# A change to a kernel

A Trainium2 kernel in raw Bass for eight cores. Each change is traced through the code before it is run; then its result is given, and at the end why.

## The inputs

From the reference program:

~~~python
kernel_name = 'mk_seq_postln_d2_jaxref_r8_812db2'
~~~

The reference program's inputs, by name, type and shape, before any split over the cores:

~~~text
L0_attn_x: float32 [4, 512, 512]
L0_attn_wq: float32 [512, 4096]
L0_attn_wk: float32 [512, 1024]
L0_attn_wv: float32 [512, 1024]
L0_attn_wo: float32 [4096, 512]
L0_ffn_w12: float32 [1024, 512]
L0_ffn_b12: float32 [1024]
L0_ffn_w3: float32 [512, 512]
L0_ffn_b3: float32 [512]
L1_attn_w_attn: float32 [512, 1536]
L1_attn_b_attn: float32 [1536]
L1_attn_w_proj: float32 [512, 512]
L1_attn_b_proj: float32 [512]
L1_ffn_w12: float32 [1024, 512]
L1_ffn_b12: float32 [1024]
L1_ffn_w3: float32 [512, 512]
L1_ffn_b3: float32 [512]
~~~

## The kernel

This version passes the check below. Parts that the changes do not touch are left out, as marked.

~~~python
import numpy as np
import concourse.bass as bass
from concourse import mybir
from contextlib import ExitStack
P = 128
CORES = 8
BATCH, SEQ, HID = 4, 512, 512
SHARE = CORES // BATCH
TT = SEQ // P
HC = HID // P
GROUPS, QH, HD = 8, 4, 128
L0_SCALE = float(HD) ** -0.5
# ... lines 13 to 24 left out
LOADS = [("kv0", "kv0", 1024), ("q0", "q0", 2048), ("kv1", "kv1", 1024), ("q1", "q1", 2048), ("o0", "o0", 2048)]
for _g in range(2, GROUPS):
    LOADS += [(f"kv{_g}", f"kv{_g % 2}", 1024), (f"q{_g}", f"q{_g % 2}", 2048),
              (f"o{_g - 1}", f"o{(_g - 1) % 2}", 2048)]
LOADS += [("up0a", "q0", 2048), ("o7", "o1", 2048), ("up0b", "q1", 2048), ("down0", "o0", 2048),
          ("key1", "kv", 2048), ("value1", "o1", 2048), ("query1", "q0", 2048), ("up1a", "q1", 2048),
          ("proj1", "o0", 2048), ("up1b", "o1", 2048), ("down1", "kv", 2048)]
SLOPES = ((2.0 ** (-2.0 ** (-(np.log2(H1) - 3)))) ** np.arange(1, H1 + 1, dtype=np.float32)).astype(np.float32)
LOAD_NO = {name: m for m, (name, _, _) in enumerate(LOADS)}
EARLY = 2
FIRST_FILL, LN_FILL = 20, 24
Q0_STAGE = ((0, 512), (1, 512), (0, 0), (1, 0))
SLOT = {name: slot for name, slot, _ in LOADS}
def build(nc, x, xT, weights, b12, b12_rows, battn, bias_rows, rope, mask0, rel, ident, headscale, out):
    f32, f32r, i32 = mybir.dt.float32, mybir.dt.float32r, mybir.dt.int32
    ALU, ACT = mybir.AluOpType, mybir.ActivationFunctionType
    ctx = ExitStack()
    with ctx:
        def sb(name, shape, dt=f32):
            return ctx.enter_context(nc.sbuf_tensor(name, shape, dt))
        def sem(name):
            return ctx.enter_context(nc.semaphore(name))
        stage = sb("stage", [P, 2, 1024])
        w_h = {s: sb(f"w{s}_h", [P, HC * 512], f32r) for s in ("q0", "q1", "o0", "o1", "kv")}
        w_l = {s: sb(f"w{s}_l", [P, HC * 512], f32r) for s in ("q0", "q1", "o0", "o1", "kv")}
        xn = sb("xn", [P, TT, HID])
        xT_h = sb("xT_h", [P, HC, SEQ], f32r)
        xT_l = sb("xT_l", [P, HC, SEQ], f32r)
        k_hl = sb("k_hl", [P, 2, 2, SEQ], f32r)
        q_hl = sb("q_hl", [P, 2, 2, SEQ], f32r)
        v_hl = sb("v_hl", [P, 2, 2, TT, P], f32r)
        with nc.sbuf_tensor("pT_hl", [P, 2, 2, 7 * P], f32r) as pT_hl:
            pass
        v_pad = sb("v_pad", [P, TT, HID // PR * 3 * D1])
        v_pad_rest = sb("v_pad_rest", [P, 2 * 2 * 7 * P - TT * HID // PR * 3 * D1])
        ring = sb("ring", [P, 4, 512])
        aT_h = sb("aT_h", [P, 4, SEQ], f32r)
        aT_l = sb("aT_l", [P, 4, SEQ], f32r)
        probs_all = sb("probs", [P, 2048])
        work = sb("work", [P, 5, 512])
        tables = sb("tables", [P, 3 * SEQ])
        rel_t = sb("rel_t", [P, ROW])
        ident_t = sb("ident_t", [P, P])
        headscale_t = sb("headscale_t", [P, CH, 2])
        bias_t = sb("bias_t", [P, HID])
        b12_t = sb("b12_t", [P, 8])
        hb12_t = sb("hb12_t", [P, 8])
        battn_t = sb("battn_t", [P, 8])
        negmax = sb("negmax", [P, 8])
        negmax1 = sb("negmax1", [P, 12])
        sums = sb("sums", [P, 8])
        recips = sb("recips", [P, 8])
# ... lines 77 to 82 stand in the diff
        q_h, q_l = q_hl[:, 0], q_hl[:, 1]
        pT_h, pT_l = pT_hl[:, 0], pT_hl[:, 1]
        x_raw = probs_all[:, :].rearrange("p (c s) -> p c s", c=HC)
        probs = probs_all[:, 0:1024].rearrange("p (a i k) -> p a i k", a=2, k=P)
        pT_raw = ring[:, :, :].rearrange("p a k -> p (a k)").rearrange("p (a j d k) -> p a j d k", a=2, d=2, k=P)
        cos_t, sin_t = tables[:, 0:SEQ], tables[:, SEQ:2 * SEQ]
        masks_t = tables[:, 2 * SEQ:2 * SEQ + 3 * P]
        older_t, same_T, older_T = (masks_t[:, a:a + P] for a in (0, P, 2 * P))
        bv_row, q_raw = tables[:, 0:HID], tuple(tables[:, a:a + OWN] for a in (HID, HID + OWN))
        recip_rows = tables[:, HID + 2 * OWN:HID + 3 * OWN].rearrange("p (i h d) -> p i h d", i=2, d=D1)
        work_all = work[:, :, :].rearrange("p a k -> p (a k)")
        probs_ring = [probs_all[:, 512 * a:512 * a + 512] for a in range(4)] + [ring[:, a, :] for a in (0, 1)]
        pT_ring = [work[:, a, :] for a in range(4)] + [ring[:, a, :] for a in (2, 3)]
        recipT, out1T = work[:, 4, 0:OWN], work[:, 4, OWN:2 * OWN]
        brows = stage[:, 0, :].rearrange("p (s f) -> p s f", s=2)
        gates = probs_all[:, :].rearrange("p (i s f) -> p i s f", i=2, s=2)
        tanhs = work_all[:, 0:2 * HID].rearrange("p (i s f) -> p i s f", i=2, s=2)
        k1_h, k1_l = (b[:, :, :, :].rearrange("p l b k -> p (l b) k") for b in (k_hl, q_hl))
        q1_h = v_hl[:, :, :, :, :].rearrange("p l b (e t) d -> p (l b) e (t d)", e=2)
        q1_l = (aT_h, aT_l)
        bank = [ctx.enter_context(nc.psum_tensor(f"bank{i}", [P, 512], f32)) for i in range(8)]
        A, S, T, O = bank[0:2], bank[2:4], bank[4:6], bank[6:8]
        S_pair = [b[:, :].rearrange("p (i d k) -> p i d k", i=2, d=2) for b in S]
        SC = bank[2], bank[3], bank[0], bank[1]
        s_ident = sem("identity_loaded")
        s_zeros = sem("zeros_ready")
        s_rope = sem("rotary_loaded")
        s_mask = sem("mask_loaded")
        s_const = sem("constants_loaded")
        s_rel = sem("distances_loaded")
        s_hb = sem("halved_bias_ready")
        s_x = sem("x_loaded")
        s_xraw = [sem(f"x_transposed_loaded{c}") for c in range(HC)]
        s_x0_h = sem("x_transposed_high_done")
        s_x0 = sem("x_transposed_ready")
        s_stage = [sem(f"stage_full{i}") for i in range(2)]
        s_high = sem("weights_high_done")
        s_high0 = sem("first_weights_high_done")
        s_q0raw = [sem(f"first_query_weights_loaded{h}") for h in range(QH)]
        s_q0 = sem("first_head_query_weights_split")
        s_split = [sem(f"weights_split{i}") for i in range(2)]
        s_bias = sem("bias_row_loaded")
        s_bv = sem("value_bias_row_loaded")
        s_biased = sem("residual_biased")
        s_store = sem("out_stored")
        s_ln = sem("layernorm_done")
        s_tr = sem("xT_bank_full")
        s_tr_h = sem("xT_high_done")
        s_xT = sem("xT_ready")
        s_a = [sem(f"proj_bank_full{i}") for i in range(2)]
# ... lines 133 to 165 left out
        s_down = sem("ffn_down_bank_full")
        s_added = sem("ffn_down_added")
        s1_own = sem("own_tokens_gathered")
        s1_vproj = sem("l1_value_bank_full")
        s1_v = sem("l1_values_ready")
        s1_kproj = sem("l1_key_bank_full")
        s1_kh = sem("l1_k_high_done")
        s1_k = sem("l1_k_ready")
        s1_qproj = sem("l1_query_bank_full")
        s1_qraw = sem("l1_q_copied")
        s1_qh = sem("l1_q_high_done")
        s1_q = sem("l1_q_ready")
        s1_s = sem("l1_scores_full")
        s1_zero = sem("l1_value_gaps_zeroed")
        s1_masked = sem("l1_scores_masked")
        s1_exp = sem("l1_exp_done")
        s1_t = sem("l1_transposes_full")
        s1_pT = [sem(f"l1_pT_copied{i}") for i in range(2)]
        s1_pv = sem("l1_quad_pv_done")
        s1_recip = sem("l1_reciprocals_ready")
        s1_rows = sem("l1_reciprocal_rows_ready")
        s1_rowsT = sem("l1_reciprocal_bank_full")
        s1_recipT = sem("l1_reciprocals_transposed")
        s1_out = sem("l1_out_normalised")
        s1_aT_h = sem("l1_aT_high_done")
        s1_aT = sem("l1_aT_ready")
        s1_pr = sem("l1_proj_full")
        s_rows = sem("up_bias_rows_loaded")
        s2_tr = sem("own_xT_bank_full")
        s2_tr_h = sem("own_xT_high_done")
        s2_xT = sem("own_xT_ready")
        s2_up = sem("own_up_bank_full")
        s2_add = sem("own_up_biased")
        s2_tanh = sem("own_tanh_done")
        s2_g = sem("own_gated")
        s2_gtr = sem("own_gated_bank_full")
        s2_g_h = sem("own_gated_high_done")
        s2_gT = sem("own_gated_ready")
        s2_down = sem("own_down_bank_full")
        c_dve = sem("vector_chain")
        s_seen = {e: sem(f"wait_passed_{e}") for e in ("dve", "pool")}
        N_ROPE, N_CONST = 2, 3
        LAST = GROUPS - 1
        HALF_TILES = ((0, 1), (2, 3))
        OWN_TILES = (0, 2)
        LN_TILES = (*HALF_TILES, *HALF_TILES, (0,), (2,), OWN_TILES)
        LN_DONE = (0, 2, 4, 6, 8, 9, 10)
        TRANSPOSES = ((0, (0, 1), 0), (1, (2, 3), 256), (2, (0, 1), 0), (3, (2, 3), 256))
        FFNS = ((1, 0, (0, 1)), (2, 256, (2, 3)))
        V_BANK = (0, 1, 6, 7)
        K_BANK, Q_BANK1 = (bank[2], bank[3], bank[0], bank[1]), (T[0], T[1], O[0], O[1])
        PROJ_BANK = (O[0], bank[0])
        XT_BANK, UP_BANK, GT_BANK, DOWN_BANK = ((bank[3], O[0]), T), bank[1:3], ((bank[3], bank[0]), T), O
        def after(eng, s, count):
            if count > 0:
                eng.wait_ge(s, count)
        def word(ap):
            return ap.bitcast(f32)
        def slot_of(name):
            slot = SLOT[name]
            return ("kv", 1024 if slot == "kv1" else 0) if slot.startswith("kv") else (slot, 0)
        def split_parts(name, i):
            key, off = slot_of(name)
            half = LOADS[LOAD_NO[name]][2] // 2
            return key, slice(off + i * half, off + (i + 1) * half), stage[:, i, 0:half]
        def stage_no(name, i):
            return LOAD_NO[name] - (LOAD_NO[name] > LOAD_NO["q0"])
        def q0_parts(h):
            i, at = Q0_STAGE[h]
            return slice(h * HC * P, (h + 1) * HC * P), stage[:, i, at:at + HC * P]
        def bank_uses(b, n):
            if n == 0:
                return 0
            return 3 * n - 1 if b else max(2, 3 * n - 2)
        def q_at(n, h):
            if n == 0:
                return ((1, 0), (0, 0), (1, 1), (0, 1))[h]
            return ((1, 0), (1, 1), (0, 2 - (n == 1)), (1, 2))[h]
        def q_done(n, h):
            b, use = q_at(n, h)
            return bank_uses(b, n) + use + 1
        def v_done(n):
            return bank_uses(0, n) + 1 + (n > 1)
        T_USE = (0, 2, 3, 4)
        def t_at(n, h):
            u = 5 * n + (1 if h is None else T_USE[h])
            return u % 2, u // 2
        def slope(H):
            return float(SLOPES[H])
        UNITS = 3 * H1 // 2
        QUADS, DUOS = UNITS // 4, UNITS // 2
        RING = 6
        def heads_of(u):
            quad, r = divmod(u, 4)
            c, kind = divmod(quad, 3)
            H = c * HPC + 2 * r
            if kind == 0:
                return [(H + e, 0, slice(e * XK, (e + 1) * XK)) for e in range(2)]
            return [(H + kind - 1, 1, slice(0, YK))]
        def outs_of(c):
            return (slice(0, OWN),) if c < CH - 1 else (slice(0, P), slice(P, OWN))
        def quad_of(c, i):
            return 3 * c + (2 if c < CH - 1 or i == 1 else 0)
        def out_no(c, i):
            return c + i
        block = ctx.enter_context(nc.Block())
        @block.sync
        def _(sp):
            def load_half(name, i):
                m = LOAD_NO[name]
                cols = LOADS[m][2] // 2
                after(sp, s_split[i], m)
                sp.dma_start(stage[:, i, 0:cols], weights[name][:, i * cols:(i + 1) * cols]).then_inc(s_stage[i], 16)
# ... lines 279 to 286 left out
            def load_q0(h):
                _, raw = q0_parts(h)
                sp.dma_start(raw, weights["q0"][:, h * HC * P:(h + 1) * HC * P]).then_inc(s_q0raw[h], 16)
            load_half("kv0", 0)
            for c in range(HC):
# ... lines 292 to 306 left out
            sp.dma_start(xn[:, :, :], x).then_inc(s_x, 16)
# ... lines 308 to 311 left out
            for name, _, _ in LOADS[4:LOAD_NO["value1"] + 1]:
# ... lines 313 to 321 left out
            load("down1")
            sp.wait_ge(s_split[0], len(LOADS))
            sp.dma_start(stage[:, 0, :], b12_rows).then_inc(s_rows, 16)
            for i, t in enumerate(OWN_TILES):
                sp.wait_ge(s_ln, LN_DONE[-1] + i + 1)
                sp.dma_start(out[:, i, :], xn[:, t, :]).then_inc(s_store, 16)
            sp.wait_ge(s_store, 2 * 16)
        @block.gpsimd
        def _(pool):
            highs = [0]
            def split_part(key, part, src):
                pool.sem_inc(s_seen["pool"], 1)
                for a in range(part.start, part.stop, 256):
                    piece, raw = slice(a, a + 256), src[:, a - part.start:a - part.start + 256]
                    highs[0] += 1
                    nc.gpsimd.tensor_copy(w_h[key][:, piece], raw).then_inc(s_high, 1)
                    pool.wait_ge(s_high, highs[0])
                    last = nc.gpsimd.tensor_tensor(w_l[key][:, piece], raw, word(w_h[key][:, piece]), ALU.subtract)
# ... lines 340 to 346 left out
            def add_bias(k, transposed, tiles):
                pool.wait_ge(s_bias, 16 * k + 16)
                pool.wait_ge(s_tr, transposed)
                for t in tiles:
                    nc.gpsimd.tensor_tensor(xn[:, t, :], xn[:, t, :], bias_t[:, :], ALU.add).then_inc(s_biased, 1)
            def add_own_bias(i):
# ... lines 353 to 355 left out
                nc.gpsimd.tensor_tensor(xn[:, t, :], xn[:, t, :], bias_t[:, :], ALU.add).then_inc(s_biased, 1)
# ... lines 357 to 361 left out
            for name, _, _ in LOADS[EARLY:LOAD_NO["query1"]]:
# ... lines 363 to 397 left out
            split("down1")
            for c in range(CH - 1):
# ... lines 400 to 404 left out
                nc.gpsimd.tensor_copy(aT_h[:, c, 0:OWN], out1T).then_inc(s1_aT_h, 1)
                pool.wait_ge(s1_aT_h, c + 1)
                nc.gpsimd.tensor_tensor(aT_l[:, c, 0:OWN], out1T, word(aT_h[:, c, 0:OWN]), ALU.subtract).then_inc(s1_aT, 1)
            pool.wait_ge(s_bias, 48)
            for i, t in enumerate(OWN_TILES):
                pool.wait_ge(s2_tr, 2 * i + 2)
                nc.gpsimd.tensor_tensor(xn[:, t, :], xn[:, t, :], bias_t[:, :], ALU.add).then_inc(s_biased, 1)
        def three(out_ap, ah, al, bh, bl, first=True, last=True, skip=False):
            nc.tensor.matmul(out_ap, ah, bh, start=first, stop=False, skip_group_check=skip)
            nc.tensor.matmul(out_ap, ah, bl, start=False, stop=False, skip_group_check=skip)
            return nc.tensor.matmul(out_ap, al, bh, start=False, stop=last, skip_group_check=skip)
        def project(out_ap, name, width, col, moving, each=None, chunks=range(HC)):
            key, off = slot_of(name)
            for c in chunks:
# ... lines 419 to 421 left out
                last = three(out_ap, w_h[key][:, a:a + P], w_l[key][:, a:a + P],
                             moving(xT_h, c), moving(xT_l, c), c == 0, c == HC - 1)
# ... lines 424 to 428 left out
        def down(out_ap, name, lo, chunks=range(4)):
            key, _ = slot_of(name)
            for c in chunks:
                last = three(out_ap, aT_h[:, c, lo:lo + P], aT_l[:, c, lo:lo + P],
                             w_h[key][:, c * 512:(c + 1) * 512], w_l[key][:, c * 512:(c + 1) * 512],
                             c == 0, c == 3)
            return last
        def k_bank(n):
            return O[1] if n < 2 else A[0]
        def v_bank(n):
            return O[0] if n == 0 else A[0]
        @block.tensor
        def _(pe):
# ... lines 442 to 446 left out
            def transpose_x(ev):
                ln, tiles, _ = TRANSPOSES[ev]
                after(pe, s_xT, 2 * ev)
                if ev == 0:
                    pe.wait_ge(s_pT_raw, QH * GROUPS)
                    for _ in range(LN_FILL):
                        nc.tensor.transpose(T[0][:, 0:P], ident_t[:, :], ident_t[:, :])
                for i, t in enumerate(tiles):
                    pe.wait_ge(s_ln, LN_DONE[ln] + i + 1)
                    for c in range(HC):
                        at = (c % 2) * 256 + i * P
                        last = nc.tensor.transpose(T[c // 2][:, at:at + P], xn[:, t, c * P:(c + 1) * P], ident_t[:, :])
# ... lines 459 to 465 left out
            def project_early(out_ap, name, width, moving, ev):
                w, _ = slot_of(name)
                for c in range(HC):
                    if c % 2 == 0:
                        pe.wait_ge(s_tr_h, 2 * ev + c // 2 + 1)
                    a = slice(c * width, c * width + P)
                    nc.tensor.matmul(out_ap, w_h[w][:, a], moving(xT_h, c), start=c == 0, stop=False)
                    nc.tensor.matmul(out_ap, w_l[w][:, a], moving(xT_h, c), start=False, stop=False)
                for c in range(HC):
                    xT_chunk(ev)(c)
                    nc.tensor.matmul(out_ap, w_h[w][:, c * width:c * width + P], moving(xT_l, c), start=False,
                                     stop=c == HC - 1)
            def l0_step(n):
# ... lines 479 to 490 left out
                def v(n):
# ... lines 492 to 494 left out
                    project(v_bank(n)[:, :], f"kv{n}", P, HC * P, all_tokens).then_inc(s_a[0] if n else s_kv0, 1)
                def q(n, h):
# ... lines 497 to 502 left out
                    project(A[b][:, :], f"q{n}", P, h * HC * P, all_tokens).then_inc(s_a[b], 1)
                def scores(h):
# ... lines 505 to 507 left out
                    for i in range(TT):
# ... lines 509 to 512 left out
                        last = three(S[i // 2][:, (i % 2) * 256 + lo:(i % 2) * 256 + 256],
# ... lines 514 to 541 left out
                def pv(n, h):
# ... lines 543 to 549 left out
                    for j in range(TT):
                        w = 2 * P if j < 3 else P
                        seg = slice(j * 2 * P, j * 2 * P + w)
                        last = three(O[b][:, j * P:j * P + w], v_hl[:, p, 0, j, :], v_hl[:, p, 1, j, :],
                                     pT_h[:, h % 2, seg], pT_l[:, h % 2, seg], j == 0, j == 3, skip=True)
                    last.then_inc(s_o[b], 1)
                def wo_tile(t):
# ... lines 557 to 561 left out
                    if t == 0:
                        down(O[b][:, :], f"o{n1}", 0, range(3))
                        pe.wait_ge(s_aT, 4 * n1 + 4)
                        down(O[b][:, :], f"o{n1}", 0, (3,)).then_inc(s_o[b], 1)
                    else:
                        down(O[b][:, :], f"o{n1}", t * P).then_inc(s_o[b], 1)
                def wo_last(t, chunks):
                    for c in chunks:
                        if t == 0:
                            pe.wait_ge(s_aT, 4 * n1 + c + 1)
                        last = down(bank[t][:, :], f"o{n1}", t * P, (c,))
                    if chunks[-1] == HC - 1:
# ... lines 574 to 641 left out
            def ffn_up(f, ms):
                needed, lo, _ = FFNS[f]
                def tokens(part, c):
                    return part[:, c, lo:lo + 256]
                for m in ms:
# ... lines 647 to 650 left out
                    if m == 0:
                        project_early(bank[m][:, 0:256], name, 512, tokens, needed - 1)
                    else:
                        project(bank[m][:, 0:256], name, 512, (m % 2) * P, tokens)
                    project(bank[m][:, 256:512], name, 512, 256 + (m % 2) * P, tokens).then_inc(s_up, 1)
            def ffn_down(f, chunks):
                _, lo, _ = FFNS[f]
# ... lines 658 to 660 left out
                for c in chunks:
                    pe.wait_ge(s_gT, 4 * f + c + 1)
                    for i in range(2):
                        last = down(O[i][:, :], "down0", lo + i * P, (c,))
                        if c == 3:
                            last.then_inc(s_down, 1)
            def l1_values(t):
                if t == 0:
                    weights_ready("value1")
                for c in range(HC):
                    if t == 0:
                        xT_chunk(2)(c)
                    last = three(bank[V_BANK[t]][:, :], xT_h[:, c, t * P:(t + 1) * P], xT_l[:, c, t * P:(t + 1) * P],
                                 w_h["o1"][:, c * 512:(c + 1) * 512], w_l["o1"][:, c * 512:(c + 1) * 512],
                                 c == 0, c == HC - 1)
                last.then_inc(s1_vproj, 1)
            def l1_keys(c, half):
                if half == 0:
# ... lines 679 to 682 left out
                tokens = slice(half * 256, half * 256 + 256)
                last = project(K_BANK[c][:, tokens], "key1", 512, c * P, lambda part, k: part[:, k, tokens],
                               xT_chunk(3) if half else None)
                if half:
# ... lines 687 to 694 left out
            def l1_scores(n):
# ... lines 696 to 699 left out
                for i in range(len(heads_of(4 * n))):
                    for term in range(3):
                        for u in range(4 * n, 4 * n + 4):
                            H, which, cols = heads_of(u)[i]
                            rows, own = slice(u % 4 * PR, (u % 4 + 1) * PR), slice(which * P, (which + 1) * P)
                            low_q = q1_l[H % 2][rows, c, OWN + own.start:OWN + own.stop]
                            last = nc.tensor.matmul(
                                SC[u % 4][:, cols], low_q if term == 2 else q1_h[rows, c, H % 2, own],
# ... lines 708 to 719 left out
            def l1_pv(n):
# ... lines 721 to 733 left out
                out_ap = O[c % 2]
                blocks = [(e, j) for e in range(2) for j in range(2)] if kind == 0 else [(kind - 1, j) for j in range(4)]
                own = slice(0, P) if kind == 0 else slice(P, OWN)
# ... lines 737 to 745 left out
            def l1_recip_transposes(c, i):
                pe.wait_ge(s1_rows, out_no(c, i) + 1)
                for t in range(2) if c < CH - 1 else (i,):
                    last = nc.tensor.transpose(O[c % 2][:, OWN + t * P:OWN + (t + 1) * P],
# ... lines 750 to 759 left out
                        pe.wait_ge(s1_aT, CH + i)
                    last = down(PROJ_BANK[i][:, :], "proj1", i * P, (c,))
                if chunks[-1] == CH - 1:
                    last.then_inc(s1_pr, 1)
            def own_transposes(i):
                pe.wait_ge(s_ln, LN_DONE[4 + i] + 1)
                if i == 1:
                    for b in range(2):
                        pe.wait_ge(s1_pT[b], UNITS // 2)
                else:
                    pe.wait_ge(s1_masked, UNITS)
                for c in range(HC):
                    last = nc.tensor.transpose(XT_BANK[i][c // 2][:, c % 2 * P:(c % 2 + 1) * P],
                                               xn[:, OWN_TILES[i], c * P:(c + 1) * P], ident_t[:, :])
                    if c % 2:
                        last.then_inc(s2_tr, 1)
            def own_up(i, half, parts=(0, 1)):
                name = f"up1{'ab'[half]}"
                key, _ = slot_of(name)
                if i == 0 and parts[0] == 0:
                    weights_ready(name)
                    pe.wait_ge(s1_masked, UNITS)
                after(pe, s2_add, (half + 1) * i)
                out_ap, tokens = UP_BANK[half][:, :], slice(i * P, (i + 1) * P)
                for c, part in [(c, part) for part in parts for c in range(HC)]:
                    weights = slice(c * 512, (c + 1) * 512)
                    if c % 2 == 0:
                        pe.wait_ge((s2_tr_h, s2_xT)[part], 2 * i + c // 2 + 1)
                    if part == 0:
                        nc.tensor.matmul(out_ap, xT_h[:, c, tokens], w_h[key][:, weights], start=c == 0, stop=False)
                        nc.tensor.matmul(out_ap, xT_h[:, c, tokens], w_l[key][:, weights], start=False, stop=False)
                    else:
                        last = nc.tensor.matmul(out_ap, xT_l[:, c, tokens], w_h[key][:, weights], start=False,
                                                stop=c == HC - 1)
                if 1 in parts:
                    last.then_inc(s2_up, 1)
            def own_gated_transposes(i, half):
                pe.wait_ge(s2_g, 2 * i + half + 1)
                pe.wait_ge(s2_xT, 2 * i + 2)
                for k in range(2):
                    last = nc.tensor.transpose(GT_BANK[i][half][:, k * P:(k + 1) * P], gates[:, i, half, k * P:(k + 1) * P],
                                               ident_t[:, :])
                last.then_inc(s2_gtr, 1)
            def own_down(i, chunks):
                if i == chunks[0] == 0:
                    weights_ready("down1")
                pe.wait_ge(s1_out, CH + 1)
                for c in chunks:
                    if c % 2 == 0:
                        pe.wait_ge(s2_gT, 2 * i + c // 2 + 1)
# ... lines 810 to 815 stand in the diff
            for n in range(GROUPS + 1):
                l0_step(n)
            transpose_x(0)
            ffn_up(0, range(3))
            transpose_x(1)
            ffn_up(0, (3,))
            ffn_up(1, (0, 1))
            ffn_down(0, range(4))
            ffn_up(1, (2, 3))
            ffn_down(1, range(2))
            transpose_x(2)
            ffn_down(1, range(2, 4))
            l1_values(0)
            l1_values(1)
            l1_keys(0, 0)
            l1_keys(1, 0)
            transpose_x(3)
            l1_keys(2, 0)
            l1_keys(3, 0)
            l1_keys(0, 1)
            l1_keys(1, 1)
            l1_queries(0)
            l1_keys(2, 1)
            l1_keys(3, 1)
            l1_scores(0)
            l1_queries(1)
            l1_values(2)
            l1_values(3)
            for n in range(QUADS):
                if n + 1 < QUADS:
                    l1_scores(n + 1)
                l1_transposes(4 * n)
                l1_transposes(4 * n + 1)
                if n > 0:
                    l1_pv(n - 1)
                    if n % 3 == 0:
                        l1_recip_transposes(n // 3 - 1, 0)
                    if n == QUADS - 2:
                        l1_recip_transposes(CH - 1, 0)
                if n < 2:
                    l1_queries(n + 2)
                l1_transposes(4 * n + 2)
                l1_transposes(4 * n + 3)
            l1_proj(0, range(CH))
            l1_pv(QUADS - 1)
            l1_recip_transposes(CH - 1, 1)
            l1_proj(1, range(CH - 1))
            own_transposes(0)
            l1_proj(1, (CH - 1,))
            own_up(0, 0)
            own_up(0, 1, (0,))
            own_transposes(1)
            own_up(0, 1, (1,))
            own_up(1, 0)
            own_gated_transposes(0, 0)
            own_gated_transposes(0, 1)
            own_up(1, 1)
            own_down(0, range(2))
# ... lines 874 to 880 stand in the diff
                return nc.scalar.activation(dst, src, ACT.Copy)
            def transpose_x(ev):
                lo = TRANSPOSES[ev][2]
                for b in range(2):
                    act.wait_ge(s_tr, 2 * ev + b + 1)
                    copy(xT_h[:, 2 * b:2 * b + 2, lo:lo + 256], T[b][:, :].rearrange("p (c s) -> p c s", c=2)) \
                        .then_inc(s_tr_h, 1)
            def l0_step(n):
                front, back = n < GROUPS, n > 0
                n1, p = n - 1, n % 2
                def swap(n, item):
                    b, full = (0, bank_uses(0, n) + 1) if item == 0 else (q_at(n, item - 1)[0], q_done(n, item - 1))
                    sbuf = item % 2
                    sidx = (3 * n + item // 2) if sbuf == 0 else (2 * n + item // 2)
                    src = k_bank(n) if item == 0 else A[b]
                    if item == 0 and n < 2:
                        act.wait_ge(s_kv0, 1 + 2 * n)
                    else:
                        act.wait_ge(s_a[b], full)
                    after(act, s_swap_free[sbuf], sidx)
                    copy(work[0:64, sbuf, :], src[64:128, :])
                    copy(work[64:128, sbuf, :], src[0:64, :]).then_inc(s_swap[sbuf], 1)
                def high(n, item):
                    dst = k_h[:, n % 2, :] if item == 0 else q_h[:, (item - 1) % 2, :]
                    act.wait_ge(s_rot, 5 * n + item + 1)
                    copy(dst, work[:, 2 + item % 2, :]).then_inc(s_rot_h, 1)
                def v_copy():
                    if n == 0:
                        act.wait_ge(s_kv0, 2)
                    else:
                        act.wait_ge(s_a[0], v_done(n))
                    copy(work[:, 4, :], v_bank(n)[:, :]).then_inc(s_vT, 1)
                    if n > 0:
                        act.wait_ge(s_vT, n + 1)
                        act.sem_inc(s_a_free[0], 1)
                def exps(h):
                    for i in range(TT):
                        act.wait_ge(s_masked, 8 * n + 2 * h + i // 2 + 1)
                        col = (h % 2) * 4 + i
                        nc.scalar.activation(probs[:, h % 2, i, :], S_pair[i // 2][:, i % 2, 1, :], ACT.Exp,
                                             bias=negmax[:, col:col + 1], scale=1.0,
                                             accum_out=sums[:, col:col + 1]).then_inc(s_exp, 1)
                def scale_probs(n, h):
                    act.wait_ge(s_recip, 4 * n + h + 1)
                    c0 = (h % 2) * 4
                    for i in range(TT):
                        pr = probs[:, h % 2, i, :]
                        last = nc.scalar.activation(pr, pr, ACT.Copy, scale=recips[:, c0 + i:c0 + i + 1])
                    last.then_inc(s_p, 1)
                def pT_high(n, h):
# ... lines 931 to 937 left out
                def aT_high(n, h):
                    act.wait_ge(s_o[h % 2], 4 * n + h // 2 + 1)
                    copy(aT_h[:, h, :], O[h % 2][:, :]).then_inc(s_aT_h, 1)
# ... lines 941 to 1007 left out
            def ffn_tanh(f, m):
                act.wait_ge(s_up, 4 * f + m + 1)
                after(act, s_g, 4 * f + m - 1)
                nc.scalar.activation(work[:, m % 2, 0:256], bank[m][:, 0:256], ACT.Tanh, scale=0.5,
                                     bias=hb12_t[:, m:m + 1]).then_inc(s_tanh, 1)
            def gated_high(f, m):
                lo = FFNS[f][1]
                act.wait_ge(s_g, 4 * f + m + 1)
                copy(aT_h[:, m, lo:lo + 256], work[:, 2 + m % 2, 0:256]).then_inc(s_g_h, 1)
            def gather_own(i):
                act.wait_ge(s_tr, 2 * (2 + i) + 2)
                t = OWN_TILES[i]
                copy(xn[64:P, t, :], xn[0:64, t + 1, :]).then_inc(s1_own, 1)
# ... lines 1021 to 1033 left out
            def l1_exp(u):
                act.wait_ge(s1_masked, u + 1)
                for H, which, cols in heads_of(u):
                    nm = (u % RING) * 2 + H % 2
                    pr = probs_ring[u % RING][:, cols]
# ... lines 1039 to 1050 left out
            def l1_recipT(c, i):
                cols = outs_of(c)[i]
                act.wait_ge(s1_rowsT, out_no(c, i) + 1)
                after(act, s1_out, out_no(c, i))
                copy(recipT[:, cols], O[c % 2][:, OWN + cols.start:OWN + cols.stop]).then_inc(s1_recipT, 1)
            def l1_aT_high(c, i):
                cols = outs_of(c)[i]
                act.wait_ge(s1_out, out_no(c, i) + 1)
                copy(aT_h[:, c, cols], out1T[:, cols]).then_inc(s1_aT_h, 1)
# ... lines 1060 to 1064 left out
            def own_tanh(i, half):
                act.wait_ge(s2_add, 2 * i + half + 1)
                nc.scalar.activation(tanhs[:, i, half, :], gates[:, i, half, 0:256], ACT.Tanh,
                                     scale=0.5).then_inc(s2_tanh, 1)
            def own_gated_high(i, half):
                act.wait_ge(s2_gtr, 2 * i + half + 1)
                copy(aT_h[:, 2 * half:2 * half + 2, i * P:(i + 1) * P],
                     GT_BANK[i][half][:, 0:256].rearrange("p (c s) -> p c s", c=2)).then_inc(s2_g_h, 1)
            def first_weights_high(name, i):
                key, part, src = split_parts(name, i)
                act.wait_ge(s_stage[i], 16 * LOAD_NO[name] + 16)
                copy(w_h[key][:, part], src).then_inc(s_high0, 1)
            def first_queries_high(h):
                part, raw = q0_parts(h)
                act.wait_ge(s_q0raw[h], 16)
                copy(w_h["q0"][:, part], raw).then_inc(s_high0, 1)
# ... lines 1081 to 1084 left out
            for c in range(HC):
# ... lines 1086 to 1153 left out
        def _(dve):
            count = [0]
            def link(ins):
                count[0] += 1
                ins.then_inc(c_dve, 1)
                dve.wait_ge(c_dve, count[0])
            nc.vector.memset(work[:, 2, 0:P], 0.0).then_inc(s_zeros, 1)
            link(nc.vector.memset(S[0][:, 0:P], -BIG))
# ... lines 1162 to 1169 left out
            def l0_step(n):
                front, back = n < GROUPS, n > 0
                n1, p = n - 1, n % 2
                def rotate(n, item):
# ... lines 1174 to 1185 left out
                    link(nc.vector.tensor_tensor(work[:, sbuf, :], work[:, sbuf, :], sin_t, ALU.mult))
                    nc.vector.tensor_tensor(rot, rot, work[:, sbuf, :], ALU.add).then_inc(s_rot, 1)
# ... lines 1188 to 1233 left out
                def aT_low(n, h):
                    dve.wait_ge(s_aT_h, 4 * n + h + 1)
                    low(aT_l[:, h, :], O[h % 2][:, :], aT_h[:, h, :]).then_inc(s_aT, 1)
                    dve.wait_ge(s_aT, 4 * n + h + 1)
                    dve.sem_inc(s_o_free[h % 2], 1)
                def accumulate(t):
                    if n1 == 0 and t == 0:
                        dve.wait_ge(s_x, 16)
                    if n1 == LAST:
                        dve.wait_ge(s_wo_last, t + 1)
                        nc.vector.tensor_tensor(xn[:, t, :], bank[t][:, :], xn[:, t, :], ALU.add).then_inc(s_whole, 1)
                        return
                    dve.wait_ge(s_o[t % 2], 4 * n1 + 3 + t // 2)
                    nc.vector.tensor_tensor(xn[:, t, :], O[t % 2][:, :], xn[:, t, :], ALU.add) \
# ... lines 1248 to 1334 left out
            def ln_tile_stats(k, t):
                link(nc.vector.bn_stats(stats[:, k, :], xn[:, t, :]))
                link(nc.vector.bn_aggr(meanvar[:, k, :], stats[:, k, :]))
            def ln_stats(ln):
                for i, t in enumerate(LN_TILES[ln]):
                    ln_tile_stats(ln_slot(ln, i), t)
            def ln_slot(ln, i):
                return OWN_TILES.index(LN_TILES[ln][i]) if len(LN_TILES[ln]) == 1 else i
            def ln_rsqrt(ln, steps):
                first = ln_slot(ln, 0)
                cols = slice(first, first + len(LN_TILES[ln]))
                half, y = newton[:, 0, cols], newton[:, 1, cols]
                for step in steps:
                    if step == 0:
                        link(nc.vector.tensor_scalar(half, meanvar[:, cols, 1], EPS, -0.5, ALU.add, ALU.mult))
                        link(nc.vector.tensor_scalar(y.bitcast(i32), half.bitcast(i32), 1, None, ALU.logical_shift_right))
                        link(nc.vector.tensor_scalar(y.bitcast(i32), y.bitcast(i32), -1.0, RSQRT_MAGIC, ALU.mult, ALU.add))
                        continue
                    for k in range(first, cols.stop):
                        half_k, y_k, z_k = (newton[:, j, k:k + 1] for j in range(3))
                        dve.wait_ge(c_dve, count[0] - (cols.stop - first) + 1)
                        nc.vector.tensor_scalar(z_k, y_k, y_k, half_k, ALU.mult, ALU.mult).then_inc(c_dve, 1)
                        count[0] += 1
                    for k in range(first, cols.stop):
                        half_k, y_k, z_k = (newton[:, j, k:k + 1] for j in range(3))
                        dve.wait_ge(c_dve, count[0] - (cols.stop - first) + 1)
                        nc.vector.tensor_scalar(y_k, z_k, 1.5, y_k, ALU.add, ALU.mult).then_inc(c_dve, 1)
                        count[0] += 1
                dve.wait_ge(c_dve, count[0])
            def ln_apply(ln):
                for i, t in enumerate(LN_TILES[ln]):
                    k = ln_slot(ln, i)
                    nc.vector.tensor_scalar(xn[:, t, :], xn[:, t, :], meanvar[:, k, 0:1], newton[:, 1, k:k + 1],
# ... lines 1368 to 1372 left out
            def ffn_gate(f, m):
                e, g = work[:, m % 2, 0:256], work[:, 2 + m % 2, 0:256]
                dve.wait_ge(s_tanh, 4 * f + m + 1)
                link(nc.vector.tensor_scalar(e, e, 0.5, 0.5, ALU.mult, ALU.add))
                link(nc.vector.scalar_tensor_tensor(g, bank[m][:, 0:256], b12_t[:, m:m + 1], e, ALU.add, ALU.mult))
                nc.vector.scalar_tensor_tensor(g, bank[m][:, 256:512], b12_t[:, 4 + m:5 + m], g,
                                               ALU.add, ALU.mult).then_inc(s_g, 1)
            def gated_low(f, m):
                lo = FFNS[f][1]
                dve.wait_ge(s_g_h, 4 * f + m + 1)
                low(aT_l[:, m, lo:lo + 256], work[:, 2 + m % 2, 0:256], aT_h[:, m, lo:lo + 256]).then_inc(s_gT, 1)
            def ffn_residual(f):
                _, _, tiles = FFNS[f]
                dve.wait_ge(s_biased, 2 * f + 2)
                for i, t in enumerate(tiles):
                    dve.wait_ge(s_down, 2 * f + i + 1)
                    last = nc.vector.tensor_tensor(xn[:, t, :], O[i][:, :], xn[:, t, :], ALU.add)
                last.then_inc(s_added, 1)
                dve.wait_ge(s_added, f + 1)
            def l1_values(t):
# ... lines 1393 to 1398 left out
                nc.vector.tensor_tensor(pairs, halves(bank[V_BANK[t]][:, :]), halves(bv_row), ALU.add).then_inc(s1_v, 1)
            def l1_k_low(c):
                dve.wait_ge(s1_kh, c + 1)
                nc.vector.scalar_tensor_tensor(k1_l[:, c, :], K_BANK[c][:, :], battn_t[:, CH + c:CH + c + 1],
                                               word(k1_h[:, c, :]), ALU.add, ALU.subtract).then_inc(s1_k, 1)
# ... lines 1404 to 1408 left out
            def l1_mask(u):
# ... lines 1410 to 1413 left out
                for H, which, cols in heads_of(u):
                    nm = (u % RING) * 2 + H % 2
                    last = nc.vector.tensor_tensor_reduce(
                        out=probs_ring[u % RING][:, cols], in0=SC[u % 4][:, cols],
                        in1=rel_t[:, XK:ROW] if which else rel_t[:, 0:XK],
                        scale=-slope(H), scalar=BIG, op0=ALU.add, op1=ALU.min, accum_out=negmax1[:, nm:nm + 1])
                last.then_inc(s1_masked, 1)
            def l1_pT(u):
                dve.wait_ge(s1_t, u + 1)
                after(dve, s1_pv, (u - RING) // 4 + 1)
                nc.vector.tensor_copy(pT_ring[u % RING], T[u % 2][:, :]).then_inc(s1_pT[u % 2], 1)
            def l1_recip(c, i):
                which = slice(0, 2) if c < CH - 1 else slice(i, i + 1)
                heads = slice(c * HPC, (c + 1) * HPC)
                dve.wait_ge(s1_exp, 4 * quad_of(c, i) + 4)
                nc.vector.reciprocal(recips1[:, which, heads], sums1[:, which, heads]).then_inc(s1_recip, 1)
            def l1_normalise(c, i):
                cols = outs_of(c)[i]
                dve.wait_ge(s1_recipT, out_no(c, i) + 1)
                after(dve, s1_aT, out_no(c, i))
                dve.wait_ge(s1_pv, quad_of(c, i) + 1)
                nc.vector.tensor_tensor(out1T[:, cols], O[c % 2][:, cols], recipT[:, cols], ALU.mult).then_inc(s1_out, 1)
            def l1_aT_low(c, i):
                cols = outs_of(c)[i]
                dve.wait_ge(s1_aT_h, out_no(c, i) + 1)
                low(aT_l[:, c, cols], out1T[:, cols], aT_h[:, c, cols]).then_inc(s1_aT, 1)
            def l1_residual(i):
                t = OWN_TILES[i]
                dve.wait_ge(s_biased, 4 + i + 1)
                dve.wait_ge(s1_pr, i + 1)
                link(nc.vector.tensor_tensor(xn[:, t, :], PROJ_BANK[i][:, :], xn[:, t, :], ALU.add))
            def own_xT_low(i):
                for b in range(2):
                    dve.wait_ge(s2_tr_h, 2 * i + b + 1)
                    cols = slice(i * P, (i + 1) * P)
                    low(xT_l[:, 2 * b:2 * b + 2, cols],
                        XT_BANK[i][b][:, 0:256].rearrange("p (c s) -> p c s", c=2),
                        xT_h[:, 2 * b:2 * b + 2, cols]).then_inc(s2_xT, 1)
            def own_add(i, half):
                if i == half == 0:
                    dve.wait_ge(s_rows, 16)
                dve.wait_ge(s2_up, 2 * i + half + 1)
                nc.vector.tensor_tensor(gates[:, i, half, :], UP_BANK[half][:, :], brows[:, half, :], ALU.add) \
                    .then_inc(s2_add, 1)
            def own_gate(i, half):
                th, x1, x2 = tanhs[:, i, half, :], gates[:, i, half, 0:256], gates[:, i, half, 256:512]
                dve.wait_ge(s2_tanh, 2 * i + half + 1)
                link(nc.vector.scalar_tensor_tensor(th, th, 1.0, x1, ALU.add, ALU.mult))
                nc.vector.scalar_tensor_tensor(x1, th, 0.5, x2, ALU.mult, ALU.mult).then_inc(s2_g, 1)
            def own_gated_low(i, half):
                dve.wait_ge(s2_g_h, 2 * i + half + 1)
                dst = (slice(None), slice(2 * half, 2 * half + 2), slice(i * P, (i + 1) * P))
                low(aT_l[dst], GT_BANK[i][half][:, 0:256].rearrange("p (c s) -> p c s", c=2), aT_h[dst]).then_inc(s2_gT, 1)
# ... lines 1467 to 1475 stand in the diff
                low(w_l[key][:, part], src, w_h[key][:, part]).then_inc(s_split[i], 1)
            def first_queries_low(h):
                part, raw = q0_parts(h)
                dve.wait_ge(s_high0, h + 2)
                low(w_l["q0"][:, part], raw, w_h["q0"][:, part]).then_inc(s_split[0] if h else s_q0, 1)
            def x_low(c):
                dve.wait_ge(s_x0_h, c + 1)
                low(xT_l[:, c, :], x_raw[:, c, :], xT_h[:, c, :]).then_inc(s_x0, 1)
            first_weights_low("kv0", 0)
            for c in range(HC):
                x_low(c)
            first_queries_low(0)
            dve.wait_ge(s_rope, 16 * N_ROPE)
            for n in range(GROUPS + 1):
                l0_step(n)
                if n == 2:
                    dve.wait_ge(s_const, 16 * N_CONST)
                    nc.vector.tensor_scalar(hb12_t[:, :], b12_t[:, :], 0.5, None, ALU.mult).then_inc(s_hb, 1)
            transpose_x(0)
            dve.wait_ge(s_whole, TT)
            layernorm(1)
            ffn_gate(0, 0)
            ffn_gate(0, 1)
            gated_low(0, 0)
            transpose_x(1)
            for f in range(2):
                for m in range(4):
                    if (f, m) == (1, 2):
                        gated_low(1, 1)
                        ffn_residual(0)
                        layernorm(2)
                    if f > 0 or m >= 2:
                        ffn_gate(f, m)
                    if (f, m) > (0, 1) and (f, m) != (1, 2):
                        gated_low(*divmod(4 * f + m - 1, 4))
            gated_low(1, 3)
            transpose_x(2)
            ffn_residual(1)
            layernorm(3)
            l1_values(0)
            l1_values(1)
            transpose_x(3)
            l1_k_low(0)
            l1_k_low(1)
            l1_q_low(0)
            l1_k_low(2)
            l1_k_low(3)
            dve.wait_ge(s_rel, 16)
            for u in range(4):
                l1_mask(u)
# ... lines 1526 to 1567 left out
            for half in range(2):
                own_gate(0, half)
# ... lines 1570 to 1586 left out
def position_tables(share):
    local, order = token_order(share)
    half = HD // 2
    inv = (np.float32(10000.0) ** (-np.arange(half, dtype=np.float32) / np.float32(half))).astype(np.float32)
# ... lines 1591 to 1600 left out
def kernel(**inputs):
# ... lines 1602 to 1637 left out
    for core in range(CORES):
# ... lines 1639 to 1641 left out
        maps.append({**shared, **position_tables(share),
                     "x": np.ascontiguousarray(xb.reshape(TT, P, HID).transpose(1, 0, 2)),
                     "xT": np.ascontiguousarray(xb.T.reshape(HC, P, SEQ).transpose(1, 0, 2))})
# ... lines 1645 to 1651 left out
    for core in range(CORES):
# ... lines 1653 to 1656 left out
~~~

## The check

Each version is built for the chip and then run in the instruction-level simulator with its race detector on. The run must end, and the outputs must be finite and agree with the reference within bounds. A version can fail by a data race, a semaphore race, a deadlock, NaN or inf, wrong values, a read of memory that it has not written, or a refusal by the build. The simulator fills memory that was never written with NaN and refuses most reads of bytes that still belong to an earlier tile.

## Change 1, to the kernel above

~~~diff
--- before.py
+++ after.py
@@ -77,6 +77,7 @@
         sums1 = sb("sums1", [P, 2, H1])
         recips1 = sb("recips1", [P, 2, H1])
         stats = sb("stats", [P, 2, 6])
+        half_stats = sb("half_stats", [P, 2, 6])
         meanvar = sb("meanvar", [P, 2, 2])
         newton = sb("newton", [P, 3, 2])
         k_h, k_l = k_hl[:, 0], k_hl[:, 1]
@@ -810,6 +811,16 @@
                     last = down(DOWN_BANK[i][:, :], "down1", i * P, (c,))
                 if chunks[-1] == HC - 1:
                     last.then_inc(s2_down, 1)
+            def own_down_halves(i):
+                pe.wait_ge(s2_gT, 2 * i + 2)
+                for half in range(2):
+                    cols = slice(half * 256, half * 256 + 256)
+                    for c in range(HC):
+                        key, _ = slot_of("down1")
+                        w = slice(c * 512 + half * 256, c * 512 + half * 256 + 256)
+                        last = three(DOWN_BANK[i][:, cols], aT_h[:, c, i * P:(i + 1) * P], aT_l[:, c, i * P:(i + 1) * P],
+                                     w_h[key][:, w], w_l[key][:, w], c == 0, c == 3)
+                    last.then_inc(s2_down, 1)
             pe.wait_ge(s_zeros, 1)
             for _ in range(FIRST_FILL):
                 nc.tensor.matmul(T[0][:, 0:P], work[:, 2, 0:P], work[:, 2, 0:P], start=True, stop=True)
@@ -874,7 +885,7 @@
             own_gated_transposes(1, 0)
             own_down(0, range(2, HC))
             own_gated_transposes(1, 1)
-            own_down(1, range(HC))
+            own_down_halves(1)
         @block.scalar
         def _(act):
             def copy(dst, src):
@@ -1467,9 +1478,17 @@
             def own_residual(i):
                 t = OWN_TILES[i]
                 dve.wait_ge(s_biased, 6 + i + 1)
-                dve.wait_ge(s2_down, i + 1)
-                link(nc.vector.tensor_tensor(xn[:, t, :], DOWN_BANK[i][:, :], xn[:, t, :], ALU.add))
-                ln_tile_stats(i, t)
+                if i == 0:
+                    dve.wait_ge(s2_down, 1)
+                    link(nc.vector.tensor_tensor(xn[:, t, :], DOWN_BANK[i][:, :], xn[:, t, :], ALU.add))
+                    ln_tile_stats(i, t)
+                    return
+                for half in range(2):
+                    cols = slice(half * 256, half * 256 + 256)
+                    dve.wait_ge(s2_down, 2 + half)
+                    link(nc.vector.tensor_tensor(xn[:, t, cols], DOWN_BANK[i][:, cols], xn[:, t, cols], ALU.add))
+                    link(nc.vector.bn_stats(half_stats[:, half, :], xn[:, t, cols]))
+                link(nc.vector.bn_aggr(meanvar[:, i, :], half_stats[:, :, :]))
             def first_weights_low(name, i):
                 key, part, src = split_parts(name, i)
                 dve.wait_ge(s_high0, 1)
~~~

### Trace

**Step 1. The hunks.**
- Hunk 1 adds SBUF tensor `half_stats`, [P, 2, 6] f32.
- Hunk 2 adds `own_down_halves(i)` on the tensor queue. It waits on `s2_gT`, writes `DOWN_BANK[i]` in columns 0:256 and then 256:512 from `aT_h`, `aT_l` and the `down1` weights, and increments `s2_down` after each half.
- Hunk 3 replaces `own_down(1, range(HC))` by `own_down_halves(1)`.
- Hunk 4 changes `own_residual(1)` on the vector queue. It makes two half-width adds gated by `s2_down` 2 and 3, two `bn_stats` into `half_stats`, and one `bn_aggr` into `meanvar[:, 1, :]`.

**Step 2. Does the new tensor fit?** Bytes per partition:
- `stage` 8192, ten weight tensors 81920, `xn` 8192, `xT_h` and `xT_l` 16384: 114688.
- `k_hl`, `q_hl`, `v_hl` 24576 and the `pT_hl` area, reused by the two `v_pad` tensors, 14336: 153600.
- `ring` 8192, `aT_h` and `aT_l` 16384, `probs` 8192, `work` 10240, `tables` 6144: 202752.
- `rel_t`, if `XK` is 256 and `YK` is 512 (their definitions are left out), 3072; `ident_t` 512; `headscale_t` 32; `bias_t` 2048: 208416.
- Three [P, 8] tables 96, `negmax` 32, `negmax1` 48, `sums` and `recips` 64, `sums1` and `recips1` 256 if `H1` is 16, `stats` 48, `meanvar` 16, `newton` 24: 209000.

Adding 48 gives 209048, against about 208 KiB. About 3.9 KB remains under those assumed constants.

**Step 3. Are the matmul operands right?** For i = 1, half = 0, c = 0, the stationary operand is `aT_h[:, 0, 128:256]` and the moving operand is weight columns 0:256. For half = 0, c = 3 they are 1536:1792. For half = 1, c = 0 they are 256:512, and for c = 3 they are 1792:2048. The old `down` used `c * 512:(c + 1) * 512`, so the two halves cover the same products. `slot_of("down1")` gives key `kv` with offset 0, so no offset is lost. Each output is [128, 256] inside one bank.

**Step 4. Which waits vanished with `own_down(1, ...)`?** The old function had `pe.wait_ge(s1_out, CH + 1)` and `s2_gT` waits of 3 and 4. The new one waits for `2 * 1 + 2 = 4` at once. `own_down(0, ...)` ran earlier on this queue and already waited for `s1_out` and for the weights (`weights_ready("down1")`). Four `own_gated_low` calls bring `s2_gT` to 4, and each follows its `s2_g_h`, so the low and high parts both exist. The last `l1_normalise` reader of `O[1]` is behind `s1_out` = CH + 1. Nothing needed before the first write has been lost.

**Step 5. Do the semaphore counts balance?** `own_down(0, range(2, HC))` brings `s2_down` to 1. The halves bring it to 2 and 3. The vector side waits for 1, then `2 + half` = 2 and 3. All increments come from the tensor queue, whose matmuls complete in order, so value 2 means that half 0 is complete. No printed wait asks for a higher value, and the tensor work waits for nothing from `own_residual(1)`. There is no cycle.

**Step 6. Does the second `start` damage the first half?** `c == 0` in half 1 clears the written bits of all of bank 7 on the four quadrants. The Trainium skill's PSUM page says this clears bits and not data. Half 0 receives no further accumulation, so its sums survive. Within half 1, c = 0 overwrites and the later matmuls add. The values are sound as arithmetic.

**Step 7. Are the vector operands sound?** The first add reads one PSUM operand and one SBUF operand. `s_biased` at 8 orders the pool write of `xn` tile 2. Each add is linked before `bn_stats` reads the same 256 columns, and each `bn_stats` is linked before `bn_aggr`. Both rows of `half_stats` are written before `half_stats[:, :, :]` is read. The halves have equal counts, so aggregation of mean and variance is well founded. The result lands in slot 1, the slot that `ln_slot(6, 1)` uses. The `stats[:, 1, :]` row is no longer needed for this tile.

**Step 8. Who holds bank 7 when the vector engine reads half 0?** `DOWN_BANK` is `O`, that is `bank[6:8]`, so `DOWN_BANK[1]` is bank 7 for both halves. The tensor queue runs twelve matmuls into `bank7[:, 0:256]`, and the last does `last.then_inc(s2_down, 1)`, value 2. The next instruction is the half 1, c = 0 matmul into `bank7[:, 256:512]`, with no wait between. The vector queue meets `dve.wait_ge(s2_down, 2)` and reads `DOWN_BANK[1][:, 0:256]`. Does anything hold the tensor engine back until that read ends? The `for half` body contains only `three` calls and the increment, and the link on `c_dve` is waited for only by the vector queue. So eleven or twelve matmul writes and the vector read are unordered.

**Step 9. Do disjoint columns make that safe?** A bank is 2 KiB per partition, 512 fp32, so columns 0:256 and 256:512 share it on all partitions. The Trainium skill's PSUM page states that a tensor write and a vector read on one bank and quadrant at the same time raise a collision, disjoint columns included, and that the reader mostly gets wrong data. Both accesses here span all four quadrants. The old code had a single increment after the whole bank was done, so this overlap is new.

**Step 10. Does the second half have the same trouble?** The half 1 read waits for value 3, after the last matmul of the kernel's tensor queue, so no writer remains. For i = 0 the read is of `O[0]`, while `own_down_halves(1)` writes `O[1]`. Those are different banks.

**Step 11. Weighing.** Space, counts, operands, accumulation and statistics hold on the printed lines. The one fault is the vector read of bank 7 half 0 beside the tensor writes of half 1. They become ready together at `s2_down` = 2, so overlap is expected unless the vector engine is late. The bytes are disjoint, so a detector that compared only bytes would miss it and the values would agree. The check counts PSUM bank conflicts among data races, so the forecast is a bank conflict reported at the first half-width add.

Verdict before the run: it fails with a data race (chance of passing: 24 in 100).

### Result

The version failed with a data race.

~~~text
PsumBankConflict: PSUM bank conflict (core 0): DVE READ(bank7) and the earlier PE WRITE(bank7) both use PSUM bank 7, partitions 0-31, and nothing orders them: the earlier instruction is PE instruction #3104 and engine DVE is only synchronized with PE instructions through #3092.
Prior Instruction I-4921 :  PE Matmult out=[dt.float32@bank7_set+256:[[512, 128], [1, 256]]] in=[dt.float32r@wkv_h_set+1792:[[2048, 128], [1, 256]], dt.float32r@aT_l_set+1664:[[2048, 128], [1, 128]]] start_tensor_calc=False stop_tensor_calc=True tile_size=(128, 128) tile_position=(0, 0)  update:S[own_down_bank_full]++1
Current Instruction I-7960 : DVE TensorTensor wait:S[own_down_bank_full]>=2 out=[dt.float32@xn_set+1024:[[2048, 128], [1, 256]]] in=[dt.float32@bank7_set:[[512, 128], [1, 256]], dt.float32@xn_set+1024:[[2048, 128], [1, 256]]] op=AluOpType.add  update:S[vector_chain]++1
~~~

## Trying a fix

Step 8 found this fault. PE #3104 is the last matmul into `bank7` at +256, #3092 the one that makes `own_down_bank_full` 2, and I-7960 the half 0 add. Half 1 needs another bank: `bank[3]`, whose readers `s2_gT` at 4 covers.

~~~diff
--- before.py
+++ after.py
@@ -218,4 +218,5 @@
         PROJ_BANK = (O[0], bank[0])
         XT_BANK, UP_BANK, GT_BANK, DOWN_BANK = ((bank[3], O[0]), T), bank[1:3], ((bank[3], bank[0]), T), O
+        HALF_BANK = (O[1], bank[3])
         def after(eng, s, count):
             if count > 0:
@@ -819,5 +820,5 @@
                         key, _ = slot_of("down1")
                         w = slice(c * 512 + half * 256, c * 512 + half * 256 + 256)
-                        last = three(DOWN_BANK[i][:, cols], aT_h[:, c, i * P:(i + 1) * P], aT_l[:, c, i * P:(i + 1) * P],
+                        last = three(HALF_BANK[half][:, cols], aT_h[:, c, i * P:(i + 1) * P], aT_l[:, c, i * P:(i + 1) * P],
                                      w_h[key][:, w], w_l[key][:, w], c == 0, c == 3)
                     last.then_inc(s2_down, 1)
@@ -1487,5 +1488,5 @@
                     cols = slice(half * 256, half * 256 + 256)
                     dve.wait_ge(s2_down, 2 + half)
-                    link(nc.vector.tensor_tensor(xn[:, t, cols], DOWN_BANK[i][:, cols], xn[:, t, cols], ALU.add))
+                    link(nc.vector.tensor_tensor(xn[:, t, cols], HALF_BANK[half][:, cols], xn[:, t, cols], ALU.add))
                     link(nc.vector.bn_stats(half_stats[:, half, :], xn[:, t, cols]))
                 link(nc.vector.bn_aggr(meanvar[:, i, :], half_stats[:, :, :]))
~~~

Half 0 stays in `bank7` and half 1 goes to `bank[3]`, so the add at `s2_down` 2 meets no tensor write in its bank. The last earlier `bank[3]` readers, `own_gated_high(0, 0)` and `own_gated_low(0, 0)`, precede `s2_gT` 4. Counts and space stay unchanged. The remaining risks are a left-out late reader of `bank[3]` and the two-row `bn_aggr`, which the conflict kept from running; both look small. Chance of passing: 90 in 100.

The patched version passed the check.

The run confirms that the bank conflict is gone and that `bn_aggr` over two rows of `half_stats` builds and agrees with the reference. The patch cures the fault and gives up nothing of the change: the half 0 add may still overlap the half 1 matmuls. The order of the earlier `bank[3]` readers rests partly on left-out calls, which the passing run bears out. The patched version was not run on a chip.

## Why change 1 failed

The deciding rule is in the Trainium skill's PSUM page: two engines that access one bank and quadrant at the same time collide, even on disjoint columns. Before the change, `own_down(1, range(HC))` incremented `s2_down` once, after the whole bank was finished, so the read had no writer beside it. By that page a chip can be harmed too: where the read and the writes overlap in time, it raises `PSUM_COLLISION` and the reader mostly gets wrong data. This kernel on a chip: not run.

The trace in hindsight. Step 8 decided it by following both queues past `s2_down` = 2, and step 9 supplied the bank rule. One phrase in step 8 is looser than the code allows: "eleven or twelve matmul writes". Half 1 issues 4 chunks times 3 = 12.

The byte totals in step 2 add up for the assumed `XK`, `YK`, `CH` and `H1`, whose definitions are left out. The assumed `H1` of 16 does not fit the printed lines: `UNITS = 3 * H1 // 2`, four units to a quad and three quads to each `c` give `CH` = `H1` / 8, and `CH` is 4 because `down` stops at `c == 3`, so `H1` is 32. `sums1` and `recips1` then take 512 bytes, the total with `half_stats` is 209304, and about 3,500 bytes remain, so the tensor still fits.

Steps 4 and 5 rest partly on left-out lines for the `own_gated_low` calls and the order around `own_residual`. The first result shows that the build accepted the space and operands, and that for this pair of PSUM accesses by two engines the detector compares banks rather than bytes. It does not test the values of the failing version. The pass of the patched version bears out the split weights, the counts and the half-width statistics, with half 1 in `bank[3]`.

To carry over. When one PSUM result is split so that a reader starts on the first part while the tensor engine fills the second, check that the parts lie in different banks or in different 32-partition quadrants, or that a wait keeps the read and the writes apart, since disjoint columns of one bank and quadrant still collide.
